# A change to a kernel

A Trainium2 kernel in raw Bass. Each change is traced through the code before it is run; then its result is given, and at the end why.

## The inputs

From the reference program:

~~~python
kernel_name = 'mk_macaron_d1_jaxref_r2_2e8390'
~~~

The reference program's inputs, by name, type and shape:

~~~text
L0_attn_x: float32 [8, 2048, 512]
L0_attn_x_proj_w: float32 [96, 512]
L0_attn_x_proj_b: float32 [96]
L0_attn_dt_proj_w: float32 [512, 64]
L0_attn_dt_proj_b: float32 [512]
L0_attn_A_log: float32 [512, 16]
L0_ffn_W_r: float32 [512, 512]
L0_ffn_W_k: float32 [512, 512]
L0_ffn_W_v: float32 [512, 512]
L0_ffn_mu_r: float32 [512]
L0_ffn_mu_k: float32 [512]
~~~

## The kernel

This version passes the check below.

~~~python
from contextlib import ExitStack
import concourse.bass as bass
from concourse import mybir
F32 = mybir.dt.float32
ALU = mybir.AluOpType
ACT = mybir.ActivationFunctionType
P = 128
T = 512
TT = T // P
D = 512
DG = D // P
N = 16
RANK = 64
PROJ = RANK + 2 * N
EPS = 1e-5
RING = 4
BG = 2
H_DEEP = 4
DBX_DEEP = 3
PER_BATCH = 4
WEIGHTS_LOADED = 16 * 11
AHEAD = 1
SUM_LATER = 6
PHASES = 4 * N
def some(piece, lag, *ks):
    return [(piece, k, lag) for k in ks]
ORDER = (some("K1", 0, 0, 1, 2, 3) + some("R1", 0, 0, 1, 2, 3)
         + some("T2", 2, 0) + some("V1", 0, 0) + some("T2", 2, 1) + some("V1", 0, 1) + some("T2", 2, 2)
         + some("V1", 0, 2) + some("T2", 2, 3) + some("V1", 0, 3)
         + some("K2", 2, 0, 1, 2, 3)
         + some("R2", 2, 0) + some("Z", 0, 0, 1, 2, 3) + some("R2", 2, 1) + some("P", 0, 0) + some("R2", 2, 2)
         + some("C", 0, 0) + some("D", 0, 0, 1, 2, 3) + some("R2", 2, 3)
         + some("T1", -1, 0) + some("V2", 2, 0) + some("T1", -1, 1) + some("V2", 2, 1)
         + some("T1", -1, 2) + some("V2", 2, 2) + some("T1", -1, 3) + some("V2", 2, 3))
PE_COST = {"T": 0.8, "Z": 0.5, "C": 0.3}
PE_STEPS = {"T": 1, "Z": 1, "K": DG, "R": DG, "V": DG, "P": DG, "C": 1, "D": 1}
ACT_STEPS = {"T": 2, "Z": 1, "K": 2, "R": 1, "V": 0, "P": 2, "C": 1, "D": 1}
LATER = dict(T=0, Z=1, K=1, R=1, V=0, P=1, C=0, D=1, mix=1)
STATS_SLOT = 10
KIND = {"1": 0, "2": 1, "Z": 2}
LAGS = range(-1, 4)
def timetable():
    pe, act, dve = ([[] for _ in range(PHASES)] for _ in range(3))
    pool = [[] for _ in range(N)]
    begun_at, filled_at, read_at, normed_at = {}, {}, {}, {}
    steps = [(lag, p, k, s) for p, k, lag in ORDER for s in range(PE_STEPS[p[0]])]
    costs = [PE_COST.get(p[0], 1.0) for _, p, _, _ in steps]
    for r, (lag, p, k, s) in enumerate(steps):
        phase = int(PHASES * sum(costs[:r]) / sum(costs))
        pe[phase].append((lag, p, k, s))
        begun_at.setdefault((p, k), lag * PHASES + phase)
        filled_at[p, k] = lag * PHASES + phase
    in_turn = sorted(filled_at, key=lambda piece: filled_at[piece] % PHASES)
    def place(table, at, *what, most=2):
        while len(table[at % PHASES]) >= most:
            at += 1
        table[at % PHASES].append((at // PHASES,) + what)
        return at
    def give_pool(at, what, k):
        slot = at // 4 + 1
        pool[slot % N].append((slot // N, what, k, 0))
        return 4 * slot - 1
    for p, k in in_turn:
        at = filled_at[p, k] + LATER[p[0]]
        for s in range(ACT_STEPS[p[0]]):
            at = place(act, at + (p[0] == "K" and s >= 1), p, k, s)
        read_at[p, k] = at
    for p, k in in_turn:
        if p[0] == "T":
            for s in range(2):
                read_at[p, k] = place(dve, read_at[p, k] + LATER["mix"] * (s == 0), p, k, s)
        if p[0] == "V":
            at = place(dve, max(filled_at[p, k], read_at["R" + p[1], k]) + LATER["V"], p, k, 0)
            read_at[p, k] = give_pool(at, "A" + p[1], k)
    for kind, at in (("2", 2 * PHASES + SUM_LATER), ("Z", read_at["V1", TT - 1] + 1), ("1", -PHASES + 4 * STATS_SLOT)):
        for s in range(TT + 1):
            if kind == "Z" and s < TT:
                at = read_at["V1", s] + 1
            at = place(dve, at, "S" + kind, 0, s)
        at = give_pool(at, "N" + kind, 0) + 2
        for s in range(TT):
            at = place(act, at, "N" + kind, 0, s, most=3)
        normed_at[kind] = at
    check_order(begun_at, filled_at, read_at, normed_at)
    return pe, act, dve, pool
def check_order(begun_at, filled_at, read_at, normed_at):
    for piece in ("T1", "T2", "Z"):
        kind = piece[-1]
        assert begun_at[piece, 0] > normed_at[kind], (piece, begun_at[piece, 0], normed_at[kind])
    for before, after, wrap in (("T2", "Z", 2), ("Z", "1", 1), ("T1", "2", -2)):
        gap = normed_at[after] - TT - filled_at[before, DG - 1] + wrap * PHASES
        assert gap > 0, (before, after, gap)
    for which in "12":
        assert begun_at["K" + which, 0] > max(read_at["T" + which, g] for g in range(DG)), ("K", which)
        assert begun_at["V" + which, 0] > max(read_at["K" + which, g] for g in range(DG)), ("V", which)
    assert begun_at["P", 0] > max(read_at["Z", g] for g in range(DG))
    assert filled_at["C", 0] > read_at["P", 0]
    flat = [(p, k) for p, k, _ in ORDER]
    for new, old in zip(flat, flat[-RING:] + flat[:-RING]):
        begun = begun_at[new] % PHASES
        read = filled_at[old] % PHASES + read_at[old] - filled_at[old]
        assert begun + PHASES * (filled_at[old] % PHASES > begun) >= read - 1, (new, old)
class Step:
    def __init__(self, i, chunks):
        self.i, self.chunks = i, chunks
    def has(self, lag):
        return 0 <= self.i - lag < self.chunks
    def due(self, entries):
        return [(p, k, s, self.i - lag) for lag, p, k, s in entries if self.has(lag)]
def bank_table(chunks):
    table = {}
    for i in range(-1, chunks + 3):
        for piece, k, lag in ORDER:
            if 0 <= i - lag < chunks:
                table[i - lag, piece, k] = len(table)
    return table
def macaron_kernel(nc, x, ident, wr_t, wk_t, wv_t, mu_r, mu_k, xp_t, xp_b, dt_t, dt_b, a_log, scratch, out):
    chunks = x.shape[0]
    fills = bank_table(chunks)
    pe_share, act_share, dve_share, pool_share = timetable()
    assert chunks % PER_BATCH == 0 and chunks >= 8
    with ExitStack() as ctx:
        def sb(name, shape):
            return ctx.enter_context(nc.sbuf_tensor(name, shape, F32))
        def ps(name, shape):
            return ctx.enter_context(nc.psum_tensor(name, shape, F32))
        def sem(name):
            return ctx.enter_context(nc.semaphore(name))
        eye = sb("eye", [P, P])
        w_r = sb("w_r", [P, DG, D])
        w_k = sb("w_k", [P, DG, D])
        w_v = sb("w_v", [P, DG, D])
        w_x = sb("w_x", [P, DG, PROJ])
        w_dt = sb("w_dt", [RANK + 1, D])
        b_x = sb("b_x", [PROJ, 1])
        mu = sb("mu", [P, 2, DG])
        one_mu = sb("one_mu", [P, 2, DG])
        neg_a = sb("neg_a", [P, DG, N])
        zero = sb("zero", [P, 2, DG])
        eps = sb("eps", [P, TT])
        minus_half = sb("minus_half", [P, TT])
        minus_one = sb("minus_one", [P, TT])
        ones = sb("ones", [P, DG])
        xs = sb("xs", [P, RING, TT, D])
        xn = sb("xn", [P, TT, D])
        mixed = sb("mixed", [P, 2, DG, T + 1])
        carry = sb("carry", [P, 2, 2, DG])
        key = sb("key", [P, DG, T])
        gate = sb("gate", [P, TT, D])
        gated = sb("gated", [P, 2, D])
        z_t = sb("z_t", [P, DG, T])
        dt_r = sb("dt_r", [RANK + 1, T])
        bc_t = sb("bc_t", [2 * N, T])
        bc_tok = sb("bc_tok", [P, 2, TT, 2 * N])
        dt = sb("dt", [P, 2, DG, T])
        u = sb("u", [P, DG, T])
        b_all = sb("b_all", [P, 2, BG, T])
        dbx = sb("dbx", [P, DBX_DEEP, DG, T])
        h = sb("h", [P, H_DEEP, DG, T])
        state = sb("state", [P, N, DG])
        stats = sb("stats", [P, 3, TT, 6])
        mean_var = sb("mean_var", [P, 3, TT, 2])
        rstd = sb("rstd", [P, 3, TT])
        shift = sb("shift", [P, 3, TT])
        spare = sb("spare", [P, 1])
        ring = ps("ring", [P, RING, 512])
        dec = ps("dec", [P, 2, 512])
        h_tok = ps("h_tok", [P, 2, 512])
        weights_in = sem("weights_in")
        consts = sem("consts")
        a_exp = sem("a_exp")
        x_in = [sem(f"x_in{b}") for b in range(RING)]
        stored = sem("stored")
        scratch_in = sem("scratch_in")
        b_in = [sem(f"b_in{b}") for b in range(2)]
        filled = sem("filled")
        done = [sem(f"done{b}") for b in range(RING)]
        bn_done = [sem(f"bn_done{k}") for k in range(3)]
        stats_ready = [sem(f"stats_ready{k}") for k in range(3)]
        small = [sem(f"small{k}") for k in range(3)]
        normed = [sem(f"normed{k}") for k in range(3)]
        turned = sem("turned")
        carried = sem("carried")
        squared = sem("squared")
        x_added = sem("x_added")
        u_ready = sem("u_ready")
        dbx_ready = sem("dbx_ready")
        saved = sem("saved")
        dec_ready = sem("dec_ready")
        scanned = sem("scanned")
        h_turned = sem("h_turned")
        summed = sem("summed")
        def after(value):
            return value if value > 0 else None
        def ffn_number(kind, j):
            if kind == 0:
                return j if j <= 2 else 2 * j - 2
            return min(2 * j + 3, chunks + j)
        def bank(j, piece, k):
            return fills[j, piece, k] % RING
        def bank_filled(it, j, piece, k):
            return filled, after(fills[j, piece, k] + 1)
        def read_through(it, j, piece, k):
            b = bank(j, piece, k)
            return done[b], after(fills[j, piece, k] // RING + 1)
        def transposed_before(it, phase):
            last = 0
            for i in (it.i - 1, it.i):
                for entries in pe_share[:phase if i == it.i else PHASES]:
                    for lag, piece, k, _ in entries:
                        if piece[0] in "TZ" and (i - lag, piece, k) in fills:
                            last = fills[i - lag, piece, k] + 1
            return last
        def program(eng, body):
            for i in range(-1, chunks + 3):
                body(Step(i, chunks))
        block = ctx.enter_context(nc.Block())
        @block.sync
        def _(sp):
            for dst, src in ((eye[:], ident), (mu[:, 0], mu_r), (mu[:, 1], mu_k), (b_x[:], xp_b),
                             (neg_a[:], a_log), (w_k[:], wk_t), (w_r[:], wr_t), (w_v[:], wv_t), (w_x[:], xp_t),
                             (w_dt[0:RANK, :], dt_t), (w_dt[RANK:RANK + 1, :], dt_b)):
                sp.dma_start(dst, src).then_inc(weights_in, 16)
            def load_b(j, group):
                half = group % 2
                rows = scratch[j % 2, BG * group:BG * (group + 1), :].unsqueeze(0).broadcast_to([P, BG, T])
                sp.dma_start(b_all[:, half], rows).then_inc(b_in[half], 16)
            def dram_chunk(tensor, j):
                return tensor[j].rearrange("(t p) d -> p t d", p=P)
            def body(it):
                if it.has(3):
                    j = it.i - 3
                    sp.wait_ge(x_added, after(TT * (ffn_number(1, j) + 1)))
                    sp.dma_start(dram_chunk(out, j), xs[:, j % RING]).then_inc(stored, 16)
                    sp.wait_ge(stored, after(16 * (j + 1)))
                if it.has(-1):
                    j = it.i + 1
                    sp.dma_start(xs[:, j % RING], dram_chunk(x, j)).then_inc(x_in[j % RING], 16)
                if it.has(1):
                    for group in range(2, N // BG):
                        sp.wait_ge(dbx_ready, after(N * (it.i - 1) + BG * (group - 1)))
                        load_b(it.i - 1, group)
                if it.has(0):
                    j = it.i
                    sp.wait_ge(*read_through(it, j, "P", 0))
                    sp.dma_start(scratch[j % 2, 0:N // 2], bc_t[0:N // 2, :]).then_inc(scratch_in, 16)
                    if (at := after(N * j - BG)) is not None:
                        sp.wait_ge(dbx_ready, at)
                    sp.dma_start(scratch[j % 2, N // 2:N], bc_t[N // 2:N, :]).then_inc(scratch_in, 16)
                    sp.wait_ge(scratch_in, after(32 * (j + 1)))
                    load_b(j, 0)
                    if (at := after(N * j)) is not None:
                        sp.wait_ge(dbx_ready, at)
                    load_b(j, 1)
            program(sp, body)
            sp.wait_ge(stored, 16 * chunks)
        @block.gpsimd
        def _(pool):
            pool.memset(zero[:], 0.0)
            pool.memset(eps[:], EPS)
            pool.memset(minus_half[:], -0.5)
            pool.memset(minus_one[:], -1.0)
            pool.memset(ones[:], 1.0)
            pool.memset(mixed[:, :, :, T:T + 1], 0.0)
            pool.wait_ge(weights_in, WEIGHTS_LOADED)
            pool.tensor_scalar(one_mu[:], mu[:], -1.0, 1.0, ALU.mult, ALU.add)
            pool.tensor_scalar(w_v[:], w_v[:], 0.25, None, ALU.mult).then_inc(consts, 1)
            pool.wait_ge(a_exp, 1)
            pool.tensor_scalar(neg_a[:], neg_a[:], -1.0, None, ALU.mult).then_inc(consts, 1)
            def scale_and_shift(it, j, kind):
                pool.wait_ge(stats_ready[kind], after(TT * (j + 1)))
                if (at := after(TT * j)) is not None:
                    pool.wait_ge(normed[kind], at)
                pool.tensor_tensor(rstd[:, kind], mean_var[:, kind, :, 1], eps[:], ALU.add).then_inc(
                    small[kind], 1)
                pool.tensor_tensor(shift[:, kind], mean_var[:, kind, :, 0], minus_one[:], ALU.mult).then_inc(
                    small[kind], 1)
                pool.wait_ge(small[kind], after(4 * j + 2))
                pool.tensor_tensor(rstd[:, kind], rstd[:, kind], minus_half[:], ALU.pow).then_inc(small[kind], 1)
                pool.wait_ge(small[kind], after(4 * j + 3))
                pool.tensor_tensor(shift[:, kind], shift[:, kind], rstd[:, kind], ALU.mult).then_inc(
                    small[kind], 1)
            def add(it, j, which, t):
                pool.wait_ge(*read_through(it, j, "V" + which, t))
                pool.tensor_tensor(xs[:, j % RING, t], xs[:, j % RING, t], gated[:, t % 2], ALU.add).then_inc(
                    x_added, 1)
            def driving_terms(it, j):
                if (at := after(N * j)) is not None:
                    pool.wait_ge(dbx_ready, at)
                for g in range(DG):
                    pool.wait_ge(*read_through(it, j, "D", g))
                    pool.tensor_tensor(u[:, g], dt[:, j % 2, g], z_t[:, g], ALU.mult).then_inc(u_ready, 1)
            def save_state(j, n):
                pool.tensor_tensor(state[:, n, :], h[:, (N * j + n) % H_DEEP, :, T - 1], ones[:],
                                   ALU.mult).then_inc(saved, 1)
            def drive(it, j, n):
                if (at := after(DG * (N * j + n - DBX_DEEP + 1))) is not None:
                    pool.wait_ge(scanned, at)
                    save_state(*divmod(N * j + n - DBX_DEEP, N))
                if n == 0:
                    pool.wait_ge(u_ready, after(DG * (j + 1)))
                if n % BG == 0:
                    group = n // BG
                    pool.wait_ge(b_in[group % 2], after(16 * (N // BG // 2 * j + group // 2 + 1)))
                b_n = b_all[:, (n // BG) % 2, n % BG].unsqueeze(1).broadcast_to([P, DG, T])
                pool.tensor_tensor(dbx[:, (N * j + n) % DBX_DEEP], u[:], b_n, ALU.mult).then_inc(dbx_ready, 1)
            def body(it):
                for slot in range(N):
                    if it.has(1):
                        drive(it, it.i - 1, slot)
                    for what, k, _, j in it.due(pool_share[slot]):
                        if what[0] == "A":
                            add(it, j, what[1], k)
                        if what[0] == "N":
                            scale_and_shift(it, j, KIND[what[1]])
                if it.has(0):
                    driving_terms(it, it.i)
            program(pool, body)
        @block.scalar
        def _(act):
            act.wait_ge(weights_in, WEIGHTS_LOADED)
            act.activation(neg_a[:], neg_a[:], ACT.Exp).then_inc(a_exp, 1)
            act.wait_ge(consts, 3)
            def decay(it, j, unit):
                n, g = unit // DG, unit % DG
                if n == 0:
                    act.wait_ge(*read_through(it, j, "D", g))
                if (at := after(N * DG * j + unit - 1)) is not None:
                    act.wait_ge(scanned, at)
                act.activation(dec[:, unit % 2], dt[:, j % 2, g], ACT.Exp,
                               scale=neg_a[:, g, n:n + 1]).then_inc(dec_ready, 1)
            def first_x_prev(it, j, kind):
                q = ffn_number(kind, j)
                if kind == 0:
                    before = 1 if j > 2 else 0
                else:
                    before = 0 if j + 2 < chunks else 1
                if (at := after(DG * q)) is not None:
                    act.wait_ge(turned, at)
                act.copy(carry[:, before], mixed[:, :, :, T]).then_inc(carried, 1)
                act.wait_ge(carried, after(2 * q + 1))
                act.copy(mixed[:, :, :, 0], zero[:] if j % PER_BATCH == 0 else carry[:, kind]).then_inc(carried, 1)
                act.wait_ge(carried, after(2 * q + 2))
            def read_bank(it, j, piece, k, step):
                b = bank(j, piece, k)
                src, free, what = ring[:, b], done[b], piece[0]
                if step == 0:
                    if what == "Z" and k == 0:
                        if (at := after(DG * j)) is not None:
                            act.wait_ge(u_ready, at)
                    if what == "P":
                        if (at := after(32 * j)) is not None:
                            act.wait_ge(scratch_in, at)
                    if what == "C":
                        if (at := after(N * TT * (j - 1))) is not None:
                            act.wait_ge(summed, at)
                    act.wait_ge(*bank_filled(it, j, piece, k))
                    if what == "T" and k == 0:
                        first_x_prev(it, j, KIND[piece[1]])
                if what == "T":
                    ins = act.activation(mixed[:, step, k, 1:T + 1], src, ACT.Copy,
                                         scale=one_mu[:, step, k:k + 1])
                    if step == 1:
                        ins.then_inc(turned, 1)
                elif what == "K" and step == 0:
                    act.activation(key[:, k], src, ACT.Relu).then_inc(free, 1)
                elif what == "K":
                    act.wait_ge(*read_through(it, j, piece, k))
                    act.activation(key[:, k], key[:, k], ACT.Square).then_inc(squared, 1)
                elif what == "R":
                    act.activation(gate[:, k], src, ACT.Tanh, scale=0.5).then_inc(free, 1)
                elif what == "Z":
                    act.copy(z_t[:, k], src).then_inc(free, 1)
                elif what == "P" and step == 0:
                    act.activation(dt_r[0:RANK, :], src[0:RANK], ACT.Identity, bias=b_x[0:RANK])
                elif what == "P":
                    act.activation(bc_t[:], src[RANK:PROJ], ACT.Identity, bias=b_x[RANK:PROJ]).then_inc(free, 1)
                elif what == "C":
                    act.copy(bc_tok[:, j % 2], src[:, 0:TT * 2 * N].rearrange("p (t c) -> p t c", t=TT)).then_inc(
                        free, 1)
                elif what == "D":
                    act.activation(dt[:, j % 2, k], src, ACT.Softplus).then_inc(free, 1)
            def normalize(it, j, kind, t, phase):
                if t == 0:
                    act.wait_ge(small[kind], after(4 * (j + 1)))
                    if (at := after(transposed_before(it, phase))) is not None:
                        act.wait_ge(filled, at)
                act.activation(xn[:, t], xs[:, j % RING, t], ACT.Identity, scale=rstd[:, kind, t:t + 1],
                               bias=shift[:, kind, t:t + 1]).then_inc(normed[kind], 1)
            def body(it):
                for phase in range(PHASES):
                    if phase + AHEAD < PHASES and it.has(1):
                        decay(it, it.i - 1, phase + AHEAD)
                    if phase + AHEAD >= PHASES and it.has(0):
                        decay(it, it.i, phase + AHEAD - PHASES)
                    for piece, k, step, j in it.due(act_share[phase]):
                        if piece[0] == "N":
                            normalize(it, j, KIND[piece[1]], step, phase)
                        else:
                            read_bank(it, j, piece, k, step)
            program(act, body)
        @block.vector
        def _(dve):
            dve.memset(dt_r[RANK:RANK + 1, :], 1.0).then_inc(consts, 1)
            dve.wait_ge(consts, 3)
            def scan(it, j, n, g):
                unit = n * DG + g
                if g == 0:
                    dve.wait_ge(dbx_ready, after(N * j + n + 1))
                    if (at := after(TT * (N * j + n - H_DEEP + 1))) is not None:
                        dve.wait_ge(h_turned, at)
                    if (at := after(N * j + n - H_DEEP + 1)) is not None:
                        dve.wait_ge(saved, at)
                dve.wait_ge(dec_ready, after(N * DG * j + unit + 1))
                dve.tensor_tensor_scan(h[:, (N * j + n) % H_DEEP, g], dec[:, unit % 2],
                                       dbx[:, (N * j + n) % DBX_DEEP, g],
                                       0.0 if j % PER_BATCH == 0 else state[:, n, g:g + 1],
                                       ALU.mult, ALU.add).then_inc(scanned, 1)
            def sum_column(it, j, unit):
                m, t = unit // TT, unit % TT
                if m == 0 and t == 0:
                    dve.wait_ge(*read_through(it, j, "C", 0))
                    dve.wait_ge(normed[2], after(TT * (j + 1)))
                dve.wait_ge(h_turned, after(N * TT * j + unit + 1))
                if (at := after(N * TT * j + unit - TT + 1)) is not None:
                    dve.wait_ge(summed, at)
                dve.scalar_tensor_tensor(
                    out=xs[:, j % RING, t], in0=h_tok[:, unit % 2], scalar=bc_tok[:, j % 2, t, N + m:N + m + 1],
                    in1=xs[:, j % RING, t], op0=ALU.mult, op1=ALU.add).then_inc(summed, 1)
            def statistics(it, j, kind, step):
                if step == 0 and kind == 0:
                    dve.wait_ge(x_in[j % RING], after(16 * (j // RING + 1)))
                if step == 0 and kind == 1:
                    dve.wait_ge(summed, after(N * TT * (j + 1)))
                if step < TT and kind == 2:
                    dve.wait_ge(x_added, after(TT * ffn_number(0, j) + step + 1))
                if step < TT:
                    if (at := after(TT * j)) is not None:
                        dve.wait_ge(stats_ready[kind], at)
                    dve.bn_stats(stats[:, kind, step], xs[:, j % RING, step]).then_inc(bn_done[kind], 1)
                else:
                    if (at := after(4 * j)) is not None:
                        dve.wait_ge(small[kind], at)
                    dve.wait_ge(bn_done[kind], after(TT * (j + 1)))
                    dve.memset(spare[:], 0.0)
                    for t in range(TT):
                        dve.bn_aggr(mean_var[:, kind, t], stats[:, kind, t]).then_inc(stats_ready[kind], 1)
            def mix(it, j, piece, k, step):
                kind, b = KIND[piece[1]], bank(j, piece, k)
                dve.wait_ge(turned, after(DG * ffn_number(kind, j) + k + 1))
                dst = mixed[:, step, k, 0:T]
                ins = dve.scalar_tensor_tensor(out=dst, in0=ring[:, b], scalar=mu[:, step, k:k + 1], in1=dst,
                                               op0=ALU.mult, op1=ALU.add)
                if step == 1:
                    ins.then_inc(done[b], 1)
            def gate_value(it, j, which, k):
                b = bank(j, "V" + which, k)
                dve.wait_ge(*bank_filled(it, j, "V" + which, k))
                dve.wait_ge(*read_through(it, j, "R" + which, k))
                if (at := after(TT * ffn_number(KIND[which], j) + k - 1)) is not None:
                    dve.wait_ge(x_added, at)
                dve.scalar_tensor_tensor(out=gated[:, k % 2], in0=gate[:, k], scalar=1.0, in1=ring[:, b],
                                         op0=ALU.add, op1=ALU.mult).then_inc(done[b], 1)
            def body(it):
                for phase in range(PHASES):
                    n, unit = phase // 4, phase % 4
                    if it.has(1):
                        scan(it, it.i - 1, n, unit)
                    if phase >= SUM_LATER and it.has(1):
                        sum_column(it, it.i - 1, phase - SUM_LATER)
                    if phase < SUM_LATER and it.has(2):
                        sum_column(it, it.i - 2, phase - SUM_LATER + PHASES)
                    for piece, k, step, j in it.due(dve_share[phase]):
                        if piece[0] == "S":
                            statistics(it, j, KIND[piece[1]], step)
                        if piece[0] == "T":
                            mix(it, j, piece, k, step)
                        if piece[0] == "V":
                            gate_value(it, j, piece[1], k)
            program(dve, body)
        @block.tensor
        def _(pe):
            pe.wait_ge(weights_in, WEIGHTS_LOADED)
            pe.wait_ge(consts, 3)
            def turn_h(it, j, unit):
                m, t = divmod(unit, TT)
                if t == 0:
                    pe.wait_ge(scanned, after(DG * (N * j + m + 1)))
                if (at := after(N * TT * j + unit - 1)) is not None:
                    pe.wait_ge(summed, at)
                for g in range(DG):
                    ins = pe.transpose(h_tok[:, unit % 2, g * P:(g + 1) * P],
                                       h[:, (N * j + m) % H_DEEP, g, t * P:(t + 1) * P], eye[:])
                ins.then_inc(h_turned, 1)
            def operands(piece, k, step):
                c = step
                cols = slice(k * P, (k + 1) * P)
                if piece[0] == "K":
                    return w_k[:, c, cols], mixed[:, 1, c, 0:T]
                if piece[0] == "R":
                    return mixed[:, 0, c, cols], w_r[:, c]
                if piece[0] == "V":
                    return key[:, c, cols], w_v[:, c]
                return w_x[:, c], z_t[:, c]
            def fill_bank(it, j, piece, k, step):
                f, b = fills[j, piece, k], bank(j, piece, k)
                what, dst = piece[0], ring[:, bank(j, piece, k)]
                cols = slice(k * P, (k + 1) * P)
                if step == 0:
                    if (at := after(f // RING)) is not None:
                        pe.wait_ge(done[b], at)
                    if what in "TZ":
                        pe.wait_ge(normed[KIND[piece[-1]]], after(TT * (j + 1)))
                    if what == "K" and k == 0:
                        pe.wait_ge(*read_through(it, j, "T" + piece[1], DG - 1))
                    if what == "V" and k == 0:
                        pe.wait_ge(squared, after(DG * (ffn_number(KIND[piece[1]], j) + 1)))
                    if what == "P":
                        pe.wait_ge(*read_through(it, j, "Z", DG - 1))
                    if what == "C":
                        pe.wait_ge(*read_through(it, j, "P", 0))
                if what in "TZ":
                    for t in range(TT):
                        ins = pe.transpose(dst[:, t * P:(t + 1) * P], xn[:, t, cols], eye[:])
                elif what == "C":
                    for t in range(TT):
                        ins = pe.matmul(dst[:, t * 2 * N:(t + 1) * 2 * N], bc_t[:, t * P:(t + 1) * P],
                                        eye[0:2 * N, 0:2 * N], start=True, stop=True)
                elif what == "D":
                    ins = pe.matmul(dst, w_dt[:, cols], dt_r[:], start=True, stop=True)
                else:
                    stationary, moving = operands(piece, k, step)
                    ins = pe.matmul(dst[0:PROJ] if what == "P" else dst, stationary, moving,
                                    start=(step == 0), stop=(step == PE_STEPS[what] - 1))
                if step == PE_STEPS[what] - 1:
                    ins.then_inc(filled, 1)
            def body(it):
                for phase in range(PHASES):
                    if phase >= SUM_LATER and it.has(1):
                        turn_h(it, it.i - 1, phase - SUM_LATER)
                    if phase < SUM_LATER and it.has(2):
                        turn_h(it, it.i - 2, phase - SUM_LATER + PHASES)
                    for piece, k, step, j in it.due(pe_share[phase]):
                        fill_bank(it, j, piece, k, step)
            program(pe, body)
def kernel(L0_attn_x, L0_attn_x_proj_w, L0_attn_x_proj_b, L0_attn_dt_proj_w, L0_attn_dt_proj_b, L0_attn_A_log,
           L0_ffn_W_r, L0_ffn_W_k, L0_ffn_W_v, L0_ffn_mu_r, L0_ffn_mu_k):
    import concourse.bacc as bacc
    import numpy as np
    from concourse.bass_utils import run_bass_kernel_spmd
    def rows(w):
        w = np.asarray(w)
        return np.ascontiguousarray(w.reshape(-1, P, w.shape[1]).transpose(1, 0, 2))
    x = np.asarray(L0_attn_x)
    batch, length, _ = x.shape
    assert length == 4 * T
    arrays = {
        "x": np.ascontiguousarray(x.reshape(batch * length // T, T, D)),
        "ident": np.eye(P, dtype=np.float32),
        "wr_t": rows(np.asarray(L0_ffn_W_r).T),
        "wk_t": rows(np.asarray(L0_ffn_W_k).T),
        "wv_t": rows(np.asarray(L0_ffn_W_v).T),
        "mu_r": np.ascontiguousarray(np.asarray(L0_ffn_mu_r).reshape(DG, P).T),
        "mu_k": np.ascontiguousarray(np.asarray(L0_ffn_mu_k).reshape(DG, P).T),
        "xp_t": rows(np.asarray(L0_attn_x_proj_w).T),
        "xp_b": np.ascontiguousarray(np.asarray(L0_attn_x_proj_b).reshape(PROJ, 1)),
        "dt_t": np.ascontiguousarray(np.asarray(L0_attn_dt_proj_w).T),
        "dt_b": np.ascontiguousarray(np.asarray(L0_attn_dt_proj_b).reshape(1, D)),
        "a_log": rows(np.asarray(L0_attn_A_log)),
    }
    nc = bacc.Bacc("TRN2", target_bir_lowering=False, num_devices=1)
    args = {name: nc.dram_tensor(f"in_{name}", a.shape, mybir.dt.from_np(a.dtype), kind="ExternalInput").ap()
            for name, a in arrays.items()}
    scratch = nc.dram_tensor("scratch_b", (2, N, T), F32, kind="Internal").ap()
    out = nc.dram_tensor("out_y", arrays["x"].shape, F32, kind="ExternalOutput").ap()
    macaron_kernel(nc, **args, scratch=scratch, out=out)
    got = run_bass_kernel_spmd(nc, [{f"in_{name}": a for name, a in arrays.items()}], core_ids=[0])
    return got.results[0]["out_y"].reshape(batch, length, D)
~~~

## The check

Each version is built for the chip and then run in the instruction-level simulator with its race detector on. The run must end, and the outputs must be finite and agree with the reference within bounds. A version can fail by a data race, a semaphore race, a deadlock, NaN or inf, wrong values, a read of memory that it has not written, or a refusal by the build. The simulator fills memory that was never written with NaN and refuses most reads of bytes that still belong to an earlier tile.

## Change 1, to the kernel above

~~~diff
--- before.py
+++ after.py
@@ -14,13 +14,19 @@
 PROJ = RANK + 2 * N
 EPS = 1e-5
 RING = 4
-BG = 2
-H_DEEP = 4
+BG = 1
+H_DEEP = 3
 DBX_DEEP = 3
+W_DEEP = 2
 PER_BATCH = 4
 WEIGHTS_LOADED = 16 * 11
 AHEAD = 1
 SUM_LATER = 6
+WEIGH_LATER = 7
+LAST_LATER = 1
+LANDING = 5
+SUMS = 2 * (N - 1) + TT
+WEIGHED = 2 * (N - 1)
 PHASES = 4 * N
 def some(piece, lag, *ks):
     return [(piece, k, lag) for k in ks]
@@ -39,6 +45,16 @@
 STATS_SLOT = 10
 KIND = {"1": 0, "2": 1, "Z": 2}
 LAGS = range(-1, 4)
+def on_vector(m, q):
+    return m == N - 1 or q % 2 == 0
+def tile_of(m, q):
+    return q if m == N - 1 else (0, 2, 1, 3)[q]
+def sums_before(m, q):
+    return 2 * m + (q if m == N - 1 else (q + 1) // 2)
+def sum_phase(m, q):
+    return 4 * m + q + SUM_LATER + (LAST_LATER if m == N - 1 and q >= 2 else 0)
+SUM_UNITS = [(m, q) for m in range(N) for q in range(TT) if on_vector(m, q)]
+WEIGHED_UNITS = [(m, q) for m in range(N) for q in range(TT) if not on_vector(m, q)]
 def timetable():
     pe, act, dve = ([[] for _ in range(PHASES)] for _ in range(3))
     pool = [[] for _ in range(N)]
@@ -72,7 +88,7 @@
         if p[0] == "V":
             at = place(dve, max(filled_at[p, k], read_at["R" + p[1], k]) + LATER["V"], p, k, 0)
             read_at[p, k] = give_pool(at, "A" + p[1], k)
-    for kind, at in (("2", 2 * PHASES + SUM_LATER), ("Z", read_at["V1", TT - 1] + 1), ("1", -PHASES + 4 * STATS_SLOT)):
+    for kind, at in (("2", 2 * PHASES + SUM_LATER + LAST_LATER), ("Z", read_at["V1", TT - 1] + 1), ("1", -PHASES + 4 * STATS_SLOT)):
         for s in range(TT + 1):
             if kind == "Z" and s < TT:
                 at = read_at["V1", s] + 1
@@ -157,6 +173,7 @@
         b_all = sb("b_all", [P, 2, BG, T])
         dbx = sb("dbx", [P, DBX_DEEP, DG, T])
         h = sb("h", [P, H_DEEP, DG, T])
+        weighed = sb("weighed", [P, W_DEEP, 2, D])
         state = sb("state", [P, N, DG])
         stats = sb("stats", [P, 3, TT, 6])
         mean_var = sb("mean_var", [P, 3, TT, 2])
@@ -190,6 +207,8 @@
         scanned = sem("scanned")
         h_turned = sem("h_turned")
         summed = sem("summed")
+        weighed_done = sem("weighed_done")
+        landed = sem("landed")
         def after(value):
             return value if value > 0 else None
         def ffn_number(kind, j):
@@ -304,10 +323,22 @@
                     pool.wait_ge(b_in[group % 2], after(16 * (N // BG // 2 * j + group // 2 + 1)))
                 b_n = b_all[:, (n // BG) % 2, n % BG].unsqueeze(1).broadcast_to([P, DG, T])
                 pool.tensor_tensor(dbx[:, (N * j + n) % DBX_DEEP], u[:], b_n, ALU.mult).then_inc(dbx_ready, 1)
+            def accumulate(j, m):
+                k = (N - 1) * j + m
+                pool.wait_ge(weighed_done, 2 * (k + 1))
+                if k > 0:
+                    pool.wait_ge(landed, 16 * k)
+                pool.dma_start(xs[:, j % RING, 2:4], weighed[:, k % W_DEEP], accum_op=ALU.add).then_inc(landed, 16)
             def body(it):
                 for slot in range(N):
+                    j, m = divmod(N * (it.i - 1) + slot - LANDING, N)
+                    if 0 <= j < chunks and m < N - 2:
+                        accumulate(j, m)
                     if it.has(1):
                         drive(it, it.i - 1, slot)
+                    j, m = divmod(N * (it.i - 1) + slot - LANDING + 1, N)
+                    if 0 <= j < chunks and m == N - 2:
+                        accumulate(j, m)
                     for what, k, _, j in it.due(pool_share[slot]):
                         if what[0] == "A":
                             add(it, j, what[1], k)
@@ -352,7 +383,7 @@
                         if (at := after(32 * j)) is not None:
                             act.wait_ge(scratch_in, at)
                     if what == "C":
-                        if (at := after(N * TT * (j - 1))) is not None:
+                        if (at := after(SUMS * (j - 1))) is not None:
                             act.wait_ge(summed, at)
                     act.wait_ge(*bank_filled(it, j, piece, k))
                     if what == "T" and k == 0:
@@ -380,6 +411,15 @@
                         free, 1)
                 elif what == "D":
                     act.activation(dt[:, j % 2, k], src, ACT.Softplus).then_inc(free, 1)
+            def weigh(it, j, m, q):
+                k, t = (N - 1) * j + m, tile_of(m, q)
+                if m == 0 and q == 1:
+                    act.wait_ge(*read_through(it, j, "C", 0))
+                act.wait_ge(h_turned, N * TT * j + TT * m + q + 1)
+                if k >= W_DEEP:
+                    act.wait_ge(landed, 16 * (k - W_DEEP + 1))
+                act.activation(weighed[:, k % W_DEEP, t - 2], h_tok[:, q % 2], ACT.Copy,
+                               scale=bc_tok[:, j % 2, t, N + m:N + m + 1]).then_inc(weighed_done, 1)
             def normalize(it, j, kind, t, phase):
                 if t == 0:
                     act.wait_ge(small[kind], after(4 * (j + 1)))
@@ -393,6 +433,11 @@
                         decay(it, it.i - 1, phase + AHEAD)
                     if phase + AHEAD >= PHASES and it.has(0):
                         decay(it, it.i, phase + AHEAD - PHASES)
+                    for m, q in WEIGHED_UNITS:
+                        if 4 * m + q + WEIGH_LATER == phase and it.has(1):
+                            weigh(it, it.i - 1, m, q)
+                        if 4 * m + q + WEIGH_LATER == phase + PHASES and it.has(2):
+                            weigh(it, it.i - 2, m, q)
                     for piece, k, step, j in it.due(act_share[phase]):
                         if piece[0] == "N":
                             normalize(it, j, KIND[piece[1]], step, phase)
@@ -416,22 +461,24 @@
                                        dbx[:, (N * j + n) % DBX_DEEP, g],
                                        0.0 if j % PER_BATCH == 0 else state[:, n, g:g + 1],
                                        ALU.mult, ALU.add).then_inc(scanned, 1)
-            def sum_column(it, j, unit):
-                m, t = unit // TT, unit % TT
-                if m == 0 and t == 0:
+            def sum_column(it, j, m, q):
+                t, number = tile_of(m, q), SUMS * j + sums_before(m, q)
+                if m == 0 and q == 0:
                     dve.wait_ge(*read_through(it, j, "C", 0))
                     dve.wait_ge(normed[2], after(TT * (j + 1)))
-                dve.wait_ge(h_turned, after(N * TT * j + unit + 1))
-                if (at := after(N * TT * j + unit - TT + 1)) is not None:
-                    dve.wait_ge(summed, at)
+                if m == N - 1 and t == 2:
+                    dve.wait_ge(landed, 16 * (N - 1) * (j + 1))
+                dve.wait_ge(h_turned, N * TT * j + TT * m + q + 1)
+                if m > 0 and t < 2:
+                    dve.wait_ge(summed, number - 1)
                 dve.scalar_tensor_tensor(
-                    out=xs[:, j % RING, t], in0=h_tok[:, unit % 2], scalar=bc_tok[:, j % 2, t, N + m:N + m + 1],
+                    out=xs[:, j % RING, t], in0=h_tok[:, q % 2], scalar=bc_tok[:, j % 2, t, N + m:N + m + 1],
                     in1=xs[:, j % RING, t], op0=ALU.mult, op1=ALU.add).then_inc(summed, 1)
             def statistics(it, j, kind, step):
                 if step == 0 and kind == 0:
                     dve.wait_ge(x_in[j % RING], after(16 * (j // RING + 1)))
                 if step == 0 and kind == 1:
-                    dve.wait_ge(summed, after(N * TT * (j + 1)))
+                    dve.wait_ge(summed, after(SUMS * (j + 1)))
                 if step < TT and kind == 2:
                     dve.wait_ge(x_added, after(TT * ffn_number(0, j) + step + 1))
                 if step < TT:
@@ -466,10 +513,12 @@
                     n, unit = phase // 4, phase % 4
                     if it.has(1):
                         scan(it, it.i - 1, n, unit)
-                    if phase >= SUM_LATER and it.has(1):
-                        sum_column(it, it.i - 1, phase - SUM_LATER)
-                    if phase < SUM_LATER and it.has(2):
-                        sum_column(it, it.i - 2, phase - SUM_LATER + PHASES)
+                    for m, q in SUM_UNITS:
+                        if sum_phase(m, q) == phase + PHASES and it.has(2):
+                            sum_column(it, it.i - 2, m, q)
+                    for m, q in SUM_UNITS:
+                        if sum_phase(m, q) == phase and it.has(1):
+                            sum_column(it, it.i - 1, m, q)
                     for piece, k, step, j in it.due(dve_share[phase]):
                         if piece[0] == "S":
                             statistics(it, j, KIND[piece[1]], step)
@@ -483,13 +532,18 @@
             pe.wait_ge(weights_in, WEIGHTS_LOADED)
             pe.wait_ge(consts, 3)
             def turn_h(it, j, unit):
-                m, t = divmod(unit, TT)
-                if t == 0:
-                    pe.wait_ge(scanned, after(DG * (N * j + m + 1)))
-                if (at := after(N * TT * j + unit - 1)) is not None:
-                    pe.wait_ge(summed, at)
+                m, q = divmod(unit, TT)
+                t = tile_of(m, q)
+                if q == 0:
+                    pe.wait_ge(scanned, DG * (N * j + m + 1))
+                before = (j, m, q - 2) if q >= 2 else (j, m - 1, q + 2) if m else (j - 1, N - 1, q + 2)
+                if before[0] >= 0:
+                    if on_vector(*before[1:]):
+                        pe.wait_ge(summed, SUMS * before[0] + sums_before(*before[1:]) + 1)
+                    else:
+                        pe.wait_ge(weighed_done, WEIGHED * before[0] + 2 * before[1] + before[2] // 2 + 1)
                 for g in range(DG):
-                    ins = pe.transpose(h_tok[:, unit % 2, g * P:(g + 1) * P],
+                    ins = pe.transpose(h_tok[:, q % 2, g * P:(g + 1) * P],
                                        h[:, (N * j + m) % H_DEEP, g, t * P:(t + 1) * P], eye[:])
                 ins.then_inc(h_turned, 1)
             def operands(piece, k, step):
~~~

### Trace

1. Hunks in order.
- Constants: `BG` 2→1, `H_DEEP` 4→3, new `W_DEEP = 2`, `SUMS` = 34, `WEIGHED` = 30.
- Helpers: `on_vector`, `tile_of`, `sums_before`, `sum_phase`, and two unit lists.
- `timetable`: kind "2" statistics start at 135 instead of 134.
- Buffers and semaphores: `weighed` [P,2,2,D], `weighed_done`, `landed`.
- Pool: `accumulate`, an accumulating DMA into `xs[:, j % RING, 2:4]`.
- Scalar: the "C" wait is rescaled; `weigh` reads `h_tok` and `bc_tok` and writes `weighed`.
- Vector: `sum_column` by (m, q); the statistics wait becomes `SUMS * (j + 1)`.
- Tensor: `turn_h` permutes tiles and waits on `summed` or `weighed_done`.

2. `BG = 1`. Is each half of `b_all` free when reloaded? `load_b(j, group)` waits `dbx_ready` ≥ 16j+group-1. The half's last reader is n = group-2, which brings the count to exactly that. Group 0 waits 16j-1 (n=14 of j-1) and group 1 waits 16j (n=15). `drive` waits 16*(8j + group//2 + 1): group 15 gives 16*(8j+8), the eighth load of that half. A second load on one `b_in` is issued only after the first was consumed, so one is in flight.

3. Can the sync queue now starve `drive`? Group 2 is needed at slot 2, and ahead of it sits the wait on `x_added` for chunk i-3. The last V2 add must therefore come before slot 2. PE cost totals 112.7; V2,3's last step starts at 111.7, phase 63, so `filled_at` = 191. T1,3 begins near 61.27, its scalar steps are at 61, and its mixes take 62. The gate lands at 191, and `give_pool` gives slot 48, that is slot 0 with lag 3. Even one full phase of displacement gives slot 1. The add precedes `drive` of slot 2, so there is no cycle.

4. `H_DEEP = 3`. For entry e = 16j+n, scan waits `h_turned` ≥ 4(e-2), covering all four turns of e-3, and `saved` ≥ e-2, covering the save of e-3. That save is issued in `drive` of e before its `dbx_ready`, which the scan waits for anyway. Overwriting slot e%3 is ordered.

5. Timetable shift. Statistics entries go to 135, 135, 136, 136, 137; phases 7 to 9 hold no earlier vector piece. 137//4+1 = 35, and the old end, 136, also gives 35. The pool slot, normalization start and asserts stay put. The last sum is at phase 70, i.e. 134, before 135.

6. Space: `b_all` falls 4 KiB, `h` falls 8 KiB, `weighed` adds 8 KiB. The total shrinks. PSUM is unchanged.

7. `accumulate` trips. k = 15j+m. For m ≤ 13 it sits at slot m+5 before `drive`; m=14 sits at slot 18, i.e. slot 2 of the next iteration, after `drive`. For m=15 neither condition holds. At i=0, 16*(-1)+slot-5 is negative and skipped; the last chunk's tail runs at i = chunks+1 under `0 <= j < chunks`. m=13 (slot 2, before) precedes m=14, so k is consecutive.

8. Is the DMA legal and ordered? Both sides are [P,2,512] fp32, issued from gpsimd; the Trainium skill (DMA: Bandwidth & Descriptors) ties accumulate to SWDGE. It also warns that any other access to the same bytes beside an accumulate can be lost. `pool.wait_ge(landed, 16 * k)` leaves one in flight, so full counts are unambiguous. Source data is ready at `weighed_done` ≥ 2(k+1), two increments per k.

9. Other users of xs tiles 2 and 3. Before the first accumulate, Z normalization must have finished reading. PE's Z transposes wait `normed[2]` ≥ 4(j+1), and they precede chunk j's `turn_h`; `weigh` waits `h_turned`, and the DMA waits `weighed_done`. V1 adds and Z statistics lie further up that chain. Vector writes only tiles 0 and 1 until m=15, where t=2 waits `landed` ≥ 240(j+1), the whole chunk. t=3 follows that wait in program order. Final statistics wait `summed` ≥ 34(j+1), hence everything landed.

10. `weigh`. `tile_of(m,1)`=2 and `tile_of(m,3)`=3, indices 0 and 1. `h_turned` ≥ 64j+4m+q+1 matches the turn number. Reusing slot k%2 waits 16(k-1), so DMA k-2 is done: k=2 waits 16. The scale is a [P,1] SBUF operand with Copy. Bytes of `bc_tok` are covered by `read_through(..."C"...)`. Overwriting `bc_tok[j%2]` waits `summed` ≥ 34(j-1); the last sums of j-2 follow `landed`, which follows all its weighs.

11. `summed` numbers. For m<15: q=0 is 2m, q=2 is 2m+1; for m=15, 30+q. Phases rise: (14,2)=64, (15,0)=66, (15,1)=67, (15,2)=69, (15,3)=70, then the next chunk's (0,0) at phase 6, emitted second. `number - 1` completes the same tile's preceding sum: (m,0) needs 2m-1, index 2(m-1). (15,1) needs 30, index 29 = (14,2), tile 1. Good.

12. PE bank reuse. Bank q%2 waits for the unit two earlier. (m,1) waits `weighed_done` 30j+2(m-1)+2; (m,3) waits 30j+2m+1. (15,1) waits 30j+30, unit (14,3). (15,3) waits sum 34j+32, index 31. Next (0,0) waits index 32 and (0,1) index 33. No bank has two simultaneous engines; the two h_tok slots are distinct 2 KiB banks.

13. Could the new waits cycle? Scan n (phase 4n) needs turn (n-3,3), PE phase 4n-3, needing weigh (n-3,1) at scalar phase 4n-4. That needs accumulate n-5, at pool slot n before `drive(n)`. Pool through slot n-1 needs scan n-4 and vector work at phase ≤ 4n-5; accumulate n-5 needs weighs by 4n-10. All are earlier. Wrap: vector phase 5 waits for accumulate 14, after `drive(2)`. That needs weigh (14,3) at scalar phase 2 and accumulate 12 at slot 1, and pool adds there depend on vector phase ≤ 3. No cycle.

14. Weighing up: no fault stands. The riskiest access is the accumulating DMA into tiles 2 and 3 next to vector and scalar users; it is closed by `pool.wait_ge(weighed_done, 2 * (k + 1))`, `pool.wait_ge(landed, 16 * k)` and `dve.wait_ge(landed, 16 * (N - 1) * (j + 1))`. The tightest progress question was the sync queue in step 3, closed by the add at slot 0. The forecast is a pass, with residual doubt about a missed cycle.

Verdict before the run: it passes the check (chance of passing: 85 in 100).

### Result

The version passed the check. It also gave the right result on a Trainium2 chip.

## Why change 1 passed

A near version deadlocked:

~~~text
DeadlockException: Deadlock detected!
simulate(): machine quiescent with 49 timeline(s) still parked — deadlock:
  core 0 I-118: parked on SemWait { wait: SyncWait { sync_type: semaphore, id: 133, ant_name: Some("dbx_ready"), wait_mode: sem_ge_imm, wait_value: Some(21), wait_reg: None }, receive_overhead_ns: 0 }
  core 0 I-1547: parked on SemWait { wait: SyncWait { sync_type: semaphore, id: 120, ant_name: Some("stats_ready1"), wait_mode: sem_ge_imm, wait_value: Some(4), wait_reg: None }, receive_overhead_ns: 35 }
[cut]
~~~

From that version to this one:

~~~diff
--- before.py
+++ after.py
@@ -24,5 +24,5 @@
 SUM_LATER = 6
 WEIGH_LATER = 7
-LAST_LATER = 2
+LAST_LATER = 1
 LANDING = 5
 SUMS = 2 * (N - 1) + TT
@@ -515,8 +515,9 @@
                         scan(it, it.i - 1, n, unit)
                     for m, q in SUM_UNITS:
+                        if sum_phase(m, q) == phase + PHASES and it.has(2):
+                            sum_column(it, it.i - 2, m, q)
+                    for m, q in SUM_UNITS:
                         if sum_phase(m, q) == phase and it.has(1):
                             sum_column(it, it.i - 1, m, q)
-                        if sum_phase(m, q) == phase + PHASES and it.has(2):
-                            sum_column(it, it.i - 2, m, q)
                     for piece, k, step, j in it.due(dve_share[phase]):
                         if piece[0] == "S":
~~~

The easiest place to break was the vector queue at the chunk boundary. The turn of the next chunk's unit (0,0) waits for `summed` ≥ 34·(j-1)+33, the sum of (15,2), because both use `h_tok` slot 0.

Here (15,2) falls at phase 69, which is phase 5 of the next iteration. (15,3) falls at phase 70, that is 6, the same phase as the new (0,0). The separate first loop, `if sum_phase(m, q) == phase + PHASES and it.has(2):`, issues the old chunk's sum first. Queue order therefore matches the `summed` numbering.

In the near version `LAST_LATER = 2` put (15,2) at phase 70, and the single loop met (0,0) first. At i=2 the vector queue waits for `h_turned` ≥ 65. The tensor queue waits for `summed` ≥ 33, whose producer stands behind that vector wait.

The message fits. Chunk 0's final statistics never run, so Pool stays at `stats_ready1` ≥ 4 in slot 3, after `drive` 3 of chunk 1 brought `dbx_ready` to 20. The wait for 21 is likely the sync queue's, before group 6. The vector and tensor waits are in the cut part. The deciding rule comes from the code: a wait must not precede, on its own queue, the increment it depends on. Either edit alone was not run.

The trace in hindsight. The forecast was right. Steps 11 to 13 decided it. Step 11 gave (15,2)=69, (15,3)=70 and the next (0,0) "emitted second"; step 12 gave the (0,0) turn its need, index 32. Together these close the near version's cycle, though step 13 treated the wrap only through the accumulate and step 14 named the sync queue as tightest. The result settles the doubt about a missed cycle for this version.

To carry over. When sums are delayed across a chunk boundary, list each queue's issue order in the shared phase, and check that the next chunk's first wait stands behind the last sum its buffer slot depends on, with the semaphore numbering in the same order.
